# A change to a kernel

A Trainium2 kernel in Tile. Each change is traced through the code before it is run; then its result is given, and at the end why.

## The inputs

From the reference program:

~~~python
kernel_name = 'mk_decoder_preln_d2_seqx_r8_1c85c8'
~~~

The reference program's inputs, by name, type and shape:

~~~text
x: float32 [16, 128, 256]
ctx_2048: float32 [16, 128, 256]
mask_1xSxS2_ff0: float32 [1, 128, 128]
L0_attn_W_Q: float32 [16, 256, 128]
L0_attn_W_K: float32 [16, 256, 128]
L0_attn_W_V: float32 [16, 256, 128]
L0_attn_W_O: float32 [16, 128, 256]
L0_attn_b_Q: float32 [16, 128]
L0_attn_b_K: float32 [16, 128]
L0_attn_b_V: float32 [16, 128]
L0_attn_b_O: float32 [256]
L0_xattn_time_decay: float32 [256]
L0_xattn_time_first: float32 [256]
L0_ffn_router_w: float32 [16, 256]
L0_ffn_w_gate: float32 [16, 256, 176]
L0_ffn_w_up: float32 [16, 256, 176]
L0_ffn_w_down: float32 [16, 176, 256]
L0_ffn_sh_gate: float32 [256, 704]
L0_ffn_sh_up: float32 [256, 704]
L0_ffn_sh_down: float32 [704, 256]
L0_ffn_sh_gate_w: float32 [256, 1]
L1_attn_g_q: float32 [256]
L1_attn_Wq: float32 [256, 256]
L1_attn_bq: float32 [256]
L1_attn_g_kv: float32 [256]
L1_attn_Wkv: float32 [256, 512]
L1_attn_bkv: float32 [512]
L1_attn_g_head: float32 [16]
L1_attn_Wo: float32 [256, 256]
L1_attn_bo: float32 [256]
L1_xattn_Wq: float32 [256, 2048]
L1_xattn_bq: float32 [2048]
L1_xattn_Wk: float32 [256, 512]
L1_xattn_bk: float32 [512]
L1_xattn_Wv: float32 [256, 512]
L1_xattn_bv: float32 [512]
L1_xattn_Wo: float32 [2048, 256]
L1_xattn_qn_w: float32 [128]
L1_xattn_kn_w: float32 [128]
L1_ffn_w_gate: float32 [832, 256]
L1_ffn_w_up: float32 [832, 256]
L1_ffn_w_down: float32 [256, 832]
~~~

## The kernel

This version passes the check below. Parts that the changes do not touch are left out, as marked.

~~~python
import math
from contextlib import ExitStack
import concourse.bass as bass
import concourse.tile as tile
from concourse import mybir
from concourse.masks import make_identity
from concourse._compat import with_exitstack
F32 = mybir.dt.float32
BF16 = mybir.dt.bfloat16
I32 = mybir.dt.int32
AF = mybir.ActivationFunctionType
ALU = mybir.AluOpType
AX = mybir.AxisListType
PSUM = bass.MemoryType.PSUM
P = 128
B = 16
S = 128
D = 256
NK = D // P
G = 4
NG = B // G
GT = G * S
H = 16
DH = 128
HD1 = 16
NKV = 4
E = 16
TOPK = 4
IMOE = 176
HR, HO = IMOE - P, P // 2
WE = 2 * P + HO + HR
CAP = B * S
ROWS = E * CAP
NTILES = B * TOPK + E - 1
ISH = 704
SHJ = (ISH + P - 1) // P
IFF = 832
FFJ = (IFF + P - 1) // P
LN_EPS = 1e-5
ATT_EPS = 1.1920928955078125e-07
RMS_EPS = 1e-6
Q_EPS = 1e-5
IGNORE = -100000.0
NEG = -1e38
MAGIC = 12582912.0
RSQ = 1.0 / math.sqrt(DH)
@with_exitstack
def decoder(ctx, tc, a, out):
    nc = tc.nc
    V, A, PE, GP = nc.vector, nc.scalar, nc.tensor, nc.gpsimd
    const = ctx.enter_context(tc.tile_pool(name="const", bufs=1))
    pools, accstack = {}, ExitStack()
    ctx.enter_context(accstack)
    def openacc():
        pools["acc"] = accstack.enter_context(tc.tile_pool(name="acc", bufs=1, space=PSUM, reuse_waits="tile"))
    openacc()
    def ps4(name, pool="main"):
        return pools[pool].tile([P, 4, P], F32, tag="ps", name=name)
    def ps1(name, pool="main"):
        return pools[pool].tile([P, 512], F32, tag="ps", name=name)
    def vector_load(name, shape, pool=const, eng=nc.scalar):
        t = pool.tile(list(shape), F32, tag=name, name=name)
        eng.dma_start(t, a[name])
        return t
    xg = [const.tile([P, G, D], F32, tag=f"x{g}", name=f"x{g}") for g in range(NG)]
    xt = [xg[b // G][:, b % G, :] for b in range(B)]
    def load_x(g, ts=(0, G)):
        lo, hi = ts
        nc.sync.dma_start(xg[g][:, lo:hi], a["x"][g * G + lo : g * G + hi].rearrange("t s d -> s t d"))
# ... lines 70 to 72 left out
    w0 = w0stack.enter_context(tc.tile_pool(name="w0", bufs=1, reuse_waits="tile"))
    wq = w0.tile([P, NK, H, DH], F32, name="wq")
    wk = w0.tile([P, NK, H, DH], F32, name="wk")
    wv = w0.tile([P, NK, H, DH], F32, name="wv")
    wo = w0.tile([P, H, D], F32, name="wo")
# ... lines 78 to 82 left out
        hs = slice(4 * r, 4 * r + 4)
# ... lines 84 to 89 left out
    ident = const.tile([P, P], F32, name="ident")
    make_identity(nc, ident)
    ident_b = const.tile([P, P], BF16, name="ident_b")
    GP.tensor_copy(ident_b, ident)
    ones = const.tile([P, P], F32, name="ones")
    V.memset(ones, 1.0)
    zeros_b = const.tile([1, 2 * D], BF16, name="zeros_b")
    V.memset(zeros_b, 0.0)
    mhalf = const.tile([P, 2 * H], F32, name="mhalf")
    GP.memset(mhalf, -0.5)
    ET, SPE = mybir.EngineType.PE, mybir.EngineType.SP
    tdecay = vector_load("L0_xattn_time_decay", [P, NK])
    tfirst = vector_load("L0_xattn_time_first", [P, NK])
    def power(v, n):
        power.last = GP.tensor_tensor(v, v, mhalf[:, :n], ALU.pow).ins
    def norm_stats(pool, g, n=G):
        st = pool.tile([P, G, 6], F32, tag="bnst", name="bnst")
        mv = pool.tile([P, G, 2], F32, tag="bnmv", name="bnmv")
        r = pool.tile([P, G], F32, tag="rstd", name="rstd")
        for t in range(G):
            V.bn_stats(st[:, t, :], xt[g * G + t])
            V.bn_aggr(mv[:, t, :], st[:, t, :])
            if (t + 1) % n == 0:
                ts = slice(t + 1 - n, t + 1)
                V.tensor_scalar_add(r[:, ts], mv[:, ts, 1], LN_EPS)
                power(r[:, ts], n)
        return mv, r
    def norm_rows(pool, g, mv, scale):
        hs = []
        for t in range(G):
            h = pool.tile([P, D], F32, tag="hrow", name="hrow", bufs=G)
            V.tensor_scalar(h, xt[g * G + t], mv[:, t, 0:1], scale[:, t : t + 1], ALU.subtract, ALU.mult)
            hs.append(h)
        return hs
    def norm_T(hs, dst, psum):
        pts = [ps4("lnT", psum) for _ in range(NK)]
        for t in range(G):
            for k in range(NK):
                PE.transpose(pts[k][:, t, :], hs[t][:, k * P : (k + 1) * P], ident)
        for k in range(NK):
            nc.any.tensor_copy(dst(k), pts[k])
    def by_tiles(hT, k):
        return hT[:, k, :].rearrange("p (t s) -> p t s", t=G)
    def rows_accumulator(name):
        return pools["acc"].tile([P, G, D], F32, tag="acc", name=name)
    def heads_out(acc, t, zT, w, h0, last):
        for i in range(4):
            ins = PE.matmul(
                acc[:, t, :], zT[:, i, :], w[:, h0 + i, :], start=h0 == 0 and i == 0 and t % 2 == 0,
                stop=last and i == 3, skip_group_check=True,
            )
        return ins.ins
    def last_dim(v, n):
        return v.unsqueeze(len(v.shape)).to_broadcast(list(v.shape) + [n])
    def softmax(pool, sc, p):
        nmax = pool.tile([P, 4], F32, tag="nmax", name="nmax", bufs=3)
        softmax.last = V.tensor_reduce(nmax, sc, AX.X, ALU.max, negate=True).ins
        rs = pool.tile([P, 4], F32, tag="rsum", name="rsum", bufs=4)
        for i in range(4):
            A.activation(p[:, i, :], sc[:, i, :], AF.Exp, bias=nmax[:, i : i + 1], accum_out=rs[:, i : i + 1])
        return rs
    def normalised(p, rs):
        V.reciprocal(rs, rs)
        V.tensor_tensor(p, p, last_dim(rs, S), ALU.mult)
    def heads_T(pool, p):
        pt = ps4("pT")
        for i in range(4):
            PE.transpose(pt[:, i, :], p[:, i, :], ident)
        pT = pool.tile([P, 4, S], F32, tag="probT", name="probT", bufs=2)
        nc.any.tensor_copy(pT, pt)
        return pT
    def pipeline(n, stages):
        for step in range(n + max(lag for _, lag in stages)):
            for f, lag in stages:
                if 0 <= step - lag < n:
                    f(step - lag)
    NQ = H // 4
    def place(u):
        return u // (NQ * G), u // G % NQ, u % G
    SP = S + 1
    rt = ctx.enter_context(tc.tile_pool(name="rt", bufs=1, side="right", reuse_waits="tile"))
    wkvstack = ExitStack()
    wkp = wkvstack.enter_context(tc.tile_pool(name="wkv", bufs=1, side="right", reuse_waits="tile"))
    def flat(v):
        return v.rearrange("p t s -> p (t s)")
    wpad = []
    def wkv_setup():
        wneg = wkp.tile([P, NK], F32, name="wneg")
        A.activation(wneg, tdecay, AF.Exp)
        V.tensor_scalar_mul(wneg, wneg, -1.0)
        for k in range(NK):
            w = wkp.tile([P, G, SP], F32, tag=f"wpad{k}", name=f"wpad{k}")
            GP.tensor_copy(w, last_dim(wneg[:, k : k + 1], SP).to_broadcast([P, G, SP]))
            GP.memset(w[:, :, 0:1], NEG)
            wpad.append(w)
        return wneg
    behind = []
    UNIT, SMALL = 15, 3
    def take(steps, credit, unit=UNIT):
        credit += unit
        while steps and credit > 0:
            cost = next(steps[0], None)
            if cost is None:
                steps.pop(0)
            else:
                credit -= cost
        return min(credit, 0)
    def wkv(g, psum):
# ... lines 198 to 202 left out
        kp = [wkp.tile([P, G, SP], F32, tag=f"kp{k}", name=f"kp{k}") for k in range(NK)]
        yield 3
        hs = norm_rows(wkp, g, mv, rstd)
# ... lines 206 to 209 left out
        for k in range(NK):
            def padded(tag, first):
                r = wkp.tile([P, G, SP], F32, tag=tag, name=tag)
                if first is not None:
                    GP.memset(r[:, :, 0:1], first)
                return r, r[:, :, :S], r[:, :, 1:]
            def plain(tag):
                return wkp.tile([P, G, S], F32, tag=tag, name=tag)
# ... lines 218 to 267 left out
    dram = ctx.enter_context(tc.tile_pool(name="dram", bufs=1, space=bass.MemoryType.DRAM))
    hs = dram.tile([ROWS, D], F32, name="hs")
    idx = rt.tile([P, B, TOPK], I32, name="idx")
    wts = rt.tile([P, B, TOPK], F32, name="wts")
    sg = rt.tile([P, B], F32, name="sg")
    upto = rt.tile([P, B + 1, E], F32, name="upto")
# ... lines 274 to 276 left out
    def some_scatters(n, after=None):
        for f, t, k in scatters[:n]:
            with tc.issue_after(after) if after else ExitStack():
                f(t, k)
        del scatters[:n]
    def route_setup():
        rw = wkp.tile([P, NK, E + 1], F32, name="rw")
        nc.scalar.dma_start(rw, a["L0_ffn_router"].rearrange("(k p) e -> p k e", p=P))
        notfirst = wkp.tile([P, G, E], F32, name="notfirst")
        GP.memset(notfirst, 1.0)
        GP.memset(notfirst[:, :, 0:1], 0.0)
        before = wkp.tile([P, P], BF16, name="before")
# ... lines 289 to 292 left out
        ones_b = wkp.tile([P, P], BF16, name="ones_b")
        GP.memset(ones_b, 1.0)
        kth = wkp.tile([P, TOPK], F32, name="kth")
        for k in range(TOPK):
            GP.memset(kth[:, k : k + 1], float(k + 1))
        first = wkp.tile([P, E], F32, name="first")
        GP.iota(first, pattern=[[CAP, E]], base=0, channel_multiplier=0, allow_small_or_imprecise_dtypes=True)
        GP.memset(upto[:, 0, :], 0.0)
        rc.update(rw=rw, notfirst=notfirst, before=before, ones_b=ones_b, kth=kth, first=first)
        pid = rt.tile([P, 1], F32, name="pid")
        GP.iota(pid, pattern=[[0, 1]], base=0, channel_multiplier=1, allow_small_or_imprecise_dtypes=True)
        jrow = rt.tile([P, P], F32, name="jrow")
        GP.iota(jrow, pattern=[[1, P]], base=0, channel_multiplier=0, allow_small_or_imprecise_dtypes=True)
        vals = rt.tile([P, 2, 2], F32, name="vals")
        start_ = rt.tile([P, 1], F32, name="start")
# ... lines 308 to 312 left out
        onehot = rt.tile([P, 2, E], F32, name="onehot")
        tie = rt.tile([P, 2], F32, name="tie")
# ... lines 315 to 318 left out
        rc.update(jrow=jrow, vals=vals, start=start_, onehot=onehot, tie=tie)
        zero = wkp.tile([P, 2 * D], F32, name="zero")
# ... lines 321 to 326 left out
    def route(g, psum):
# ... lines 328 to 330 left out
        def small(tag, shape, dt=F32):
            return wkp.tile(list(shape), dt, tag=tag, name=tag)
        tiles = slice(g * G, (g + 1) * G)
        mv, rstd = norm_stats(wkp, g)
        hg = rt.tile([P, G, D], F32, tag="hg", name="hg")
# ... lines 336 to 339 left out
        hT = rt.tile([P, NK, GT], F32, tag=f"hT{g}", name=f"hT{g}")
# ... lines 341 to 344 left out
        plg = pools[psum].tile([P, G, 32], F32, tag="ps", name="plg")
# ... lines 346 to 380 left out
        def count(src):
            V.tensor_tensor_scan(
                rank.rearrange("p t e -> p (t e)"), rc["notfirst"].rearrange("p t e -> p (t e)"),
                src.rearrange("p t e -> p (t e)"), 0.0, ALU.mult, ALU.add,
            )
# ... lines 386 to 403 left out
        pc = pools[psum].tile([P, 2, G, E], F32, tag="ps", name="pcnt")
# ... lines 405 to 419 left out
        both = small("both", [P, G, TOPK, E])
        def over_k(v):
            return v.unsqueeze(2).to_broadcast([P, G, TOPK, E])
# ... lines 423 to 432 left out
        def scatter(t, k):
            b = g * G + t
            ins = GP.indirect_dma_start(
                hs[:, :], bass.IndirectOffsetOnAxis(ap=idx[:, b, k : k + 1], axis=0), hg[:, t, :], None,
            ).ins
            tc.declare_no_dep(ins, group="hs", reason="no two tokens of an expert have one place")
            tc.add_to_no_dep_group("hs", ins)
# ... lines 440 to 443 left out
    def wkv_and_route(g, psum):
        yield from wkv(g, psum)
        yield from route(g, psum)
    psum0 = ExitStack()
    for name, n in (("main", 4), ("side", 2)):
        pools[name] = psum0.enter_context(tc.tile_pool(name=f"ps_{name}", bufs=n, space=PSUM, reuse_waits="tile"))
    with tc.tile_pool(name="l0", bufs=2, reuse_waits="tile") as wk0:
        hTs, qTs, kTs, live, accs, norms = {}, {}, {}, {}, {}, {}
        side, last_pool, credit = [], [], [0]
        bo_row = wk0.tile([P, D], F32, name="bo_row", bufs=1)
        def bias_rows():
            pb = ps1("pbo", "side")
            for k in range(NK):
                PE.transpose(pb[:, k * P : (k + 1) * P], bO[:, k : k + 1].to_broadcast([P, P]), ident)
            V.tensor_copy(bo_row, pb[:, :D])
        def norm0(g, part):
            if part == 0:
                norms[g] = norm_stats(wk0, g, G if g else G // 2)
            elif part == 1:
                norms[g] = norm_rows(wk0, g, *norms[g])
            else:
                hTs[g] = wk0.tile([P, NK, GT], F32, tag="hT", name="hT")
                norm_T(norms.pop(g), lambda k: by_tiles(hTs[g], k), "side")
        def add_bias(g):
            GP.tensor_tensor(xg[g], xg[g], bo_row.unsqueeze(1).to_broadcast([P, G, D]), ALU.add)
        def project(g, hq, i):
            h = 4 * hq + i
            for w, bias, dst, tag in ((wq, bQ, qTs, "qT"), (wk, bK, kTs, "kT")):
                pj = ps1("proj")
                for k in range(NK):
                    PE.matmul(pj, w[:, k, h, :], hTs[g][:, k, :], start=k == 0, stop=k == NK - 1)
                r = wk0.tile([P, GT], F32, tag=tag, name=tag, bufs=8)
                A.activation(r, pj, AF.Identity, bias=bias[:, h : h + 1])
                dst[g, hq, i] = r
        def scores(u):
# ... lines 479 to 483 left out
            sc = wk0.tile([P, 4, S], F32, tag="sc", name="sc", bufs=3)
# ... lines 485 to 495 left out
            v = wk0.tile([P, 4, DH], F32, tag="v", name="v", bufs=4)
# ... lines 497 to 499 left out
        def ahead(u):
            g, hq, t = place(u)
            if hq == NQ - 2 and t < 3 and g + 1 < NG:
                with tc.issue_after(softmax.last):
                    norm0(g + 1, t)
            if hq == 0 and t == 2:
                add_bias(g)
            if (u // G + 1) < NG * NQ:
                project(*place(u + G)[:2], t)
        def turn(u):
            p, v = live[u]
            live[u] = heads_T(wk0, p), v
        def values(u):
            g, hq, t = place(u)
            pT, v = live.pop(u)
            pz = ps4("z")
            for i in range(4):
                PE.matmul(pz[:, i, :], v[:, i, :], pT[:, i, :], start=True, stop=True)
            zT = wk0.tile([P, 4, S], F32, tag="zT", name="zT", bufs=2)
            V.tensor_tensor(zT, pz, last_dim(bV[:, 4 * hq : 4 * hq + 4], S), ALU.add)
            live[u] = zT
        def project_out(u):
            g, hq, t = place(u)
            if u + 4 >= NG * NQ * G:
                between(u + 4)
            if hq == 0 and t == 0:
                accs[g] = rows_accumulator("acc_l0")
            behind[:] = [heads_out(accs[g], t, live.pop(u), wo, 4 * hq, hq == NQ - 1)]
            if hq == NQ - 1 and t % 2 == 1:
                x = xg[g][:, t - 1 : t + 1, :]
                V.tensor_tensor(x, x, accs[g][:, t - 1 : t + 1, :], ALU.add)
                if t == G - 1:
                    side.append(wkv_and_route(g, "side" if g + 1 < NG else "main"))
        def between(u):
            some_scatters(2 if u < NG * NQ * G - 4 else 4, last_pool[0])
            with tc.issue_after(softmax.last):
                credit[0] = take(side, credit[0], 20)
        for part in range(3):
# ... lines 538 to 552 left out
    tps = psum1.enter_context(tc.tile_pool(name="tps", bufs=4, space=PSUM, reuse_waits="tile"))
    for name, n, bufs in (("acc", "acc1", 1), ("main", "ps1", 2)):
        pools[name] = psum2.enter_context(
            tc.tile_pool(name=n, bufs=bufs, space=PSUM, side="right", reuse_waits="tile")
        )
    qp = ctx.enter_context(tc.tile_pool(name="ternary", bufs=1, reuse_waits="tile"))
    moestack = ExitStack()
    shstack = ExitStack()
    mp = moestack.enter_context(tc.tile_pool(name="moe", bufs=3, reuse_waits="tile"))
    shp = shstack.enter_context(tc.tile_pool(name="shared", bufs=1, reuse_waits="tile"))
    wsh = shp.tile([P, 2 * NK * ISH + SHJ * D], F32, name="wsh")
    wsg = wsh[:, : NK * ISH].rearrange("p (k i) -> p k i", k=NK)
    wsu = wsh[:, NK * ISH : 2 * NK * ISH].rearrange("p (k i) -> p k i", k=NK)
    wsd = wsh[:, 2 * NK * ISH :].rearrange("p (j d) -> p j d", d=D)
    nc.sync.dma_start(wsg, a["L0_ffn_sh_gate"].rearrange("(k p) i -> p k i", p=P))
    nc.sync.dma_start(wsu, a["L0_ffn_sh_up"].rearrange("(k p) i -> p k i", p=P))
    nfull, HP, HT = ISH // P, P // 2, GT // 2
    assert ISH - nfull * P == HP
    nc.sync.dma_start(wsd[:, :nfull, :], a["L0_ffn_sh_down"][: nfull * P, :].rearrange("(j p) d -> p j d", p=P))
    for c in range(2):
        nc.sync.dma_start(wsd[c * HP : (c + 1) * HP, nfull, :], a["L0_ffn_sh_down"][nfull * P :, :])
    wd = mp.tile([P, E, 2, D], F32, name="wd", bufs=1)
    wdown = a["L0_ffn_w_down"].rearrange("e p d -> p e d")
    nc.sync.dma_start(wd[:, :, 0, :], wdown[:P])
    nc.sync.dma_start(wd[:HR, :, 1, :], wdown[P:])
    acts, saccs, last_pe = {}, {}, []
    def sh_hidden(u):
        g, j = divmod(u, SHJ)
        cols = slice(j * P, min((j + 1) * P, ISH))
        n = GT if j < nfull else HT
        pg, pu = tps.tile([P, GT], F32, tag="t", name="pg"), tps.tile([P, GT], F32, tag="t", name="pu")
        for w, d in ((wsg, pg), (wsu, pu)):
            for k in range(NK):
                for c in range(GT // n):
                    ins = PE.matmul(
                        d[c * HP : c * HP + cols.stop - cols.start, :n], w[:, k, cols],
                        routed_T[g][:, k, c * n : (c + 1) * n], start=k == 0, stop=k == NK - 1,
                    )
        last_pe[:] = [ins.ins]
        s = shp.tile([P, GT], F32, tag="silu", name="silu", bufs=2)
        A.activation(s[:, :n], pg[:, :n], AF.Silu)
        act = shp.tile([P, GT], F32, tag="act", name="act", bufs=3)
        sh_hidden.last = V.tensor_tensor(act[:, :n], s[:, :n], pu[:, :n], ALU.mult).ins
        acts[u] = act
    def sh_down(u):
        g, j = divmod(u, SHJ)
        if j == 0:
            saccs[g] = rows_accumulator("acc_sh")
        acc, act = saccs[g], acts.pop(u)
        for t in range(G) if j < nfull else (0, 2, 1, 3):
            r, at = (slice(0, P), t) if j < nfull else (slice(t // 2 * HP, (t // 2 + 1) * HP), t % 2)
            with tc.issue_after(sh_down.last) if j == 0 and t % 2 else ExitStack():
                sh_down.last = PE.matmul(
                    acc[:, t, :], act[r, at * S : (at + 1) * S], wsd[r, j, :], start=j == 0 and t % 2 == 0,
                    stop=j == SHJ - 1, skip_group_check=True,
                ).ins
        if j == SHJ - 1:
            for t in range(G):
                b = g * G + t
                V.scalar_tensor_tensor(xt[b], acc[:, t, :], sg[:, b : b + 1], xt[b], ALU.mult, ALU.add)
    why = "the map holds each of its candidates once"
    NB = 8
    held, where, live, wes = {}, {}, {}, {}
    def fetch(j):
        row = nc.values_load(
            tmapT[0:1, 1, j : j + 1], engines=[SPE], min_val=0, max_val=ROWS - P, skip_runtime_bounds_check_because=why,
        )
        where[j] = row
        e = nc.values_load(
            tmapT[0:1, 0, j : j + 1], engines=[SPE], min_val=0, max_val=E - 1, skip_runtime_bounds_check_because=why,
        )
        wes[j] = mp.tile([P, NK, WE], F32, tag="we", name="we", bufs=4)
        nc.sync.dma_start(
            wes[j].rearrange("p k i -> p (k i)"), a["L0_ffn_w_in"][bass.ds(e, 1)].rearrange("e p i -> (e p) i"),
        )
        hx = mp.tile([P, D], F32, tag="hx", name="hx", bufs=4)
        ins = nc.sync.dma_start(hx, hs[bass.ds(row, P), :]).ins
        tc.declare_no_dep(ins, group="stores", reason="each tile has rows of its own")
        tc.add_to_no_dep_group("fetches", ins)
        live[j] = hx
    tmapT = rt.tile([1, 2, P], I32, name="tmapT")
    def tile_map():
        per = rt.tile([P, 2, B], F32, name="per")
        for h in range(2):
            sel = mp.tile([P, B, E], F32, tag="ey", name="sel")
# ... lines 638 to 642 left out
        key = rt.tile([P, 2], F32, name="key")
        V.tensor_reduce(key, per, AX.X, ALU.add)
        V.scalar_tensor_tensor(key, key, 2.0 * P, rc["tie"], ALU.mult, ALU.add)
        diag = mp.tile([P, 2, P], F32, tag="hxT", name="diag")
# ... lines 647 to 650 left out
        with tc.issue_after(behind[0]):
            for h in range(2):
                PE.matmul(pkey[:, h * P : (h + 1) * P], ones, diag[:, h, :], start=True, stop=True)
        yield UNIT
        for h in range(2):
            lower = mp.tile([P, 2 * P], F32, tag="hx", name="lower", bufs=4)
# ... lines 657 to 671 left out
    def map_and_first():
        yield from tile_map()
        while scatters:
            yield UNIT
        for j in range(2):
            fetch(j)
    steps = [tail, map_and_first()]
    def advance(u):
        behind[:] = last_pe
        with tc.issue_after(sh_hidden.last):
            advance.credit = take(steps, advance.credit, 10 if u % SHJ == 0 else 17)
        if u == 0:
            advance.power = power.last
        if u >= 2:
            some_scatters(4, advance.power)
    advance.credit = 0
    pipeline(NG * SHJ, [(sh_hidden, 0), (sh_down, 1), (advance, 0)])
    assert not steps and not scatters
    wkvstack.close()
    shstack.close()
    c1 = ctx.enter_context(tc.tile_pool(name="c1", bufs=1, side="right", reuse_waits="tile"))
    xa = ctx.enter_context(tc.tile_pool(name="xa", bufs=1, side="right", reuse_waits="tile"))
    big = ctx.enter_context(tc.tile_pool(name="big", bufs=1, side="right", reuse_waits="tile"))
    wbig = big.tile([P, 2 * NK * NKV * DH + NK * H * DH + H * D], F32, name="wbig")
    raws = [wbig[:, i * FFJ * D : (i + 1) * FFJ * D] for i in range(3)]
    chores = []
    def load(t, src):
        chores.append(lambda: nc.sync.dma_start(t, src))
    def constant(name, shape, src=None):
        t = c1.tile(list(shape), F32, tag=name, name=name)
        load(t, a[name] if src is None else src)
        return t
    def broadcast_load(name, n):
        return constant(name, [P, n], a[name].partition_broadcast(P))
    def by_rows(name):
        return a[name].rearrange("(k p) n -> p k n", p=P)
# ... lines 708 to 721 left out
    def to_shifted(src, scale, lo, hi, eng):
        eng.tensor_scalar(src, src, scale, MAGIC, ALU.mult, ALU.add)
        return eng.tensor_scalar(src, src, MAGIC + hi, MAGIC + lo, ALU.min, ALU.max).ins
    def to_ints(dst, src, scale, lo, hi, eng):
        ins = to_shifted(src, scale, lo, hi, eng)
        A.activation(dst, src, AF.Copy, bias=-MAGIC)
        return ins
    wq3 = {}
    def ternary(name, shape, loads):
        n = shape[1] * shape[2]
        got = {}
        def fetch_():
            w = got["raw"] = raws.pop()
            loads(w[:, :n].rearrange("p (k n) -> p k n", k=shape[1]))
        def sums_(i):
            if i == 0:
                got["part"] = qp.tile([P, 4], F32, tag=f"{name}s", name=f"{name}s")
            with tc.issue_after(softmax.last):
                V.tensor_reduce(
                    got["part"][:, i : i + 1], got["raw"][:, i * n // 4 : (i + 1) * n // 4], AX.X, ALU.add,
                    apply_absolute_value=True,
                )
        def mean_():
            pm = ps1("wsum", "wide")
            PE.matmul(pm[:, 0:4], ones, got["part"], start=True, stop=True)
            mean = qp.tile([P, 1], F32, tag=f"{name}m", name=f"{name}m")
            V.tensor_reduce(mean, pm[:, 0:4], AX.X, ALU.add)
            V.tensor_scalar(mean, mean, 1.0 / (IFF * D), Q_EPS, ALU.mult, ALU.max)
            inv = qp.tile([P, 1], F32, tag=f"{name}i", name=f"{name}i")
            V.reciprocal(inv, mean)
            w = qp.tile(list(shape), BF16, tag=name, name=name)
            got["inv"] = inv
            wq3[name] = w, mean
        def ints_(i):
            if i < 4:
                to_shifted(got["raw"][:, i * n // 4 : (i + 1) * n // 4], got["inv"], -1.0, 1.0, GP)
            if i > 0:
                at = slice((i - 1) * n // 4, i * n // 4)
                with tc.issue_after(inner.last):
                    A.activation(
                        wq3[name][0].rearrange("p k n -> p (k n)")[:, at], got["raw"][:, at], AF.Copy, bias=-MAGIC,
                    )
        def spaced(f, i):
            return [lambda: f(i), *nothing * 2]
        nothing = [lambda: None]
# ... lines 767 to 772 left out
    def down_loads(w):
        nlast = IFF - (FFJ - 1) * P
        GP.memset(w[:, FFJ - 1, :], 0.0)
        src = a["L1_ffn_w_downT"]
        nc.sync.dma_start(w[:, : FFJ - 1, :], src[: (FFJ - 1) * P, :].rearrange("(j p) d -> p j d", p=P))
        nc.sync.dma_start(w[:nlast, FFJ - 1, :], src[(FFJ - 1) * P :, :])
    ternary("wgq", [P, NK, IFF], lambda w: nc.sync.dma_start(w, by_rows("L1_ffn_w_gateT")))
    ternary("wuq", [P, NK, IFF], lambda w: nc.sync.dma_start(w, by_rows("L1_ffn_w_upT")))
    ternary("wdq", [P, FFJ, D], down_loads)
    psum2.close()
    pools["wide"] = ctx.enter_context(tc.tile_pool(name="wide", bufs=4, space=PSUM, side="right", reuse_waits="tile"))
    def turn_in(j):
        hx = live[j]
        pt = tps.tile([P, NK, P], F32, tag="t", name="pht")
        for k in range(NK):
            PE.transpose(pt[:, k, :], hx[:, k * P : (k + 1) * P], ident)
        hT = mp.tile([P, NK, P], F32, tag="hxT", name="hxT")
        A.copy(hT, pt)
        live[j] = hT
    def inner(j):
        if j % NB == 0:
# ... lines 794 to 796 left out
            )
            for i, v in enumerate(vals):
                held[j + i] = v
        hT = live[j]
        pg, we = tps.tile([P, 3, P], F32, tag="t", name="pgu"), wes.pop(j)
        for i, n in ((0, P), (1, P), (2, HO + HR)):
            for k in range(NK):
                PE.matmul(pg[:n, i, :], we[:, k, i * P : i * P + n], hT[:, k, :], start=k == 0, stop=k == NK - 1)
        s = mp.tile([P, 2, P], F32, tag="esilu", name="esilu", bufs=2)
        A.activation(s[:, 0, :], pg[:, 0, :], AF.Silu)
        inner.last = A.activation(s[:HR, 1, :], pg[:HR, 2, :], AF.Silu).ins
        act = mp.tile([P, 2, P], F32, tag="eact", name="eact")
        V.tensor_tensor(act[:, 0, :], s[:, 0, :], pg[:, 1, :], ALU.mult)
        softmax.last = V.tensor_tensor(act[:HR, 1, :], s[:HR, 1, :], pg[HO : HO + HR, 2, :], ALU.mult).ins
        live[j] = act
    def outer(j):
        aT = live.pop(j)
        py = tps.tile([P, D], F32, tag="t", name="pey")
        for k, n in ((0, P), (1, HR)):
            ins = PE.matmul(
                py, aT[:n, k, :], wd[:n, bass.ds(held[j], 1), k, :].rearrange("p e d -> p (e d)"),
                start=k == 0, stop=k == 1,
            )
        last_pe[:] = [ins.ins]
        y = mp.tile([P, D], F32, tag="ey", name="ey")
        nc.any.tensor_copy(y, py)
        ins = nc.sync.dma_start(hs[bass.ds(where[j], P), :], y).ins
        for group in ("stores", "fetches", "gathers"):
            tc.declare_no_dep(ins, group=group, reason="each tile has rows of its own")
        tc.add_to_no_dep_group("stores", ins)
    U = B * NKV
    def flat2(v):
        return v.rearrange("p k n -> p (k n)")
    moments, rows = {}, {}
    def behind_maxima():
        return tc.issue_after(softmax.last) if softmax.last else ExitStack()
    def row_stats(b):
        st = xa.tile([P, 6], F32, tag="bnst", name="bnst", bufs=2)
        mv = xa.tile([P, 2], F32, tag="bnmv", name="bnmv", bufs=6)
        V.bn_stats(st, xt[b])
        V.bn_aggr(mv, st)
        r = xa.tile([P, 1], F32, tag="rstd", name="rstd", bufs=6)
        V.tensor_scalar_add(r, mv[:, 1:2], LN_EPS)
        power(r, 1)
        moments[b] = mv, r
    def row_norm(b):
        mv, r = moments.pop(b)
        h = xa.tile([P, D], F32, tag="hrow", name="hrow", bufs=4)
        with behind_maxima():
            V.tensor_scalar(h, xt[b], mv[:, 0:1], r, ALU.subtract, ALU.mult)
        return h
    def rows_T(h, name, hT=None):
        pt = ps1(name, "wide")
        for k in range(NK):
            PE.transpose(pt[:, k * S : (k + 1) * S], h[:, k * P : (k + 1) * P], ident)
        if hT is None:
            hT = xa.tile([P, NK, S], F32, tag=name, name=name, bufs=2)
        A.copy(flat2(hT), pt[:, :D])
        return hT
    gh = xa.tile([P, 1], F32, name="gh")
# ... lines 857 to 859 left out
    def scaled(w, k, g):
        with tc.issue_after(softmax.last):
            V.tensor_scalar_mul(w[:, k, :], w[:, k, :], g[:, k : k + 1])
    for k in range(NK):
        for w, g in ((wq1, gq1), (wkv1, gkv1)):
            chores.extend([lambda w=w, k=k, g=g: scaled(w, k, g)])
    def prepared():
        V.tensor_tensor(gh, gh, gh, ALU.mult)
        V.tensor_scalar_mul(gh, gh, 1.0 / math.sqrt(HD1))
        for i in range(4):
            V.tensor_tensor(gh, gh, ident[:, 32 * i + HD1 : 32 * i + HD1 + 1], ALU.add)
    spread, vaug = [], []
    for tag in ("hT3", "hg"):
        r = rt.tile([P, 2 * H, 32], F32, tag=tag, name="spread")
# ... lines 874 to 876 left out
    for i in range(2):
        r = xa.tile([P, H, 32], F32, tag=f"vaug{i}", name=f"vaug{i}")
# ... lines 879 to 881 left out
    def by_heads(v):
        return v.rearrange("p (h d) -> p h d", d=HD1)
    def sa_scale(c):
        mv, r = moments[c]
        ms = xa.tile([P, 1], F32, tag="ms", name="ms", bufs=2)
        with behind_maxima():
            V.tensor_scalar(ms, mv[:, 1:2], r, r, ALU.mult, ALU.mult)
        V.tensor_scalar_add(ms, ms, ATT_EPS)
        power(ms, 1)
        rows[c] = ms
    def sa_rows(c):
        with behind_maxima():
            V.tensor_tensor(moments[c][1], moments[c][1], rows[c], ALU.mult)
        rows[c] = row_norm(c)
    def sa_norm_T(c):
        hT1[c] = rows_T(rows.pop(c), "hT1")
    def sa_project(c):
# ... lines 899 to 903 left out
        r = xa.tile([P, 2 * D], F32, tag="qk", name="qk", bufs=2)
# ... lines 905 to 907 left out
        sq = xa.tile([P, 2 * H, HD1], F32, tag="sq1", name="sq1", bufs=1)
        A.activation(sq.rearrange("p h d -> p (h d)"), r, AF.Square)
        ss = xa.tile([P, 2 * H], F32, tag="ss1", name="ss1", bufs=2)
# ... lines 911 to 914 left out
    def turned(c, o, name):
        pt = ps4(name, "wide")
        for j in range(4):
            PE.transpose(pt[:, j, :], spread[c % 2][:, o + 4 * j : o + 4 * j + 4, :].rearrange("p h d -> p (h d)"), ident)
        return pt
    def sa_split(c):
        with tc.issue_after(softmax.late or softmax.last):
            V.tensor_tensor(
                spread[c % 2][:, :, :HD1], by_heads(qk1.pop(c)), last_dim(sums1.pop(c), HD1), ALU.mult,
            )
        pqT = turned(c, 0, "pqT")
        qT = xa.tile([P, 4, S], F32, tag="qT1", name="qT1", bufs=2)
        A.activation(qT, pqT, AF.Copy, scale=gh)
        pkT = turned(c, H, "pkT1")
        kT = xa.tile([P, 4, S], F32, tag="kT1", name="kT1", bufs=2)
        A.copy(kT, pkT)
        heads1[c] = qT, kT
    def sa_scores(c):
        qT, kT = heads1[c]
        ps = [ps4("sc1", "wide") for _ in range(4)]
        for j in range(4):
            for i in range(4):
                r = slice(32 * i, 32 * i + HD1)
                PE.matmul(ps[i][:, j, :], qT[r, j, :], kT[r, j, :], start=True, stop=True)
        nm = xa.tile([P, 4, 4], F32, tag="nm", name="nm", bufs=2)
        for i in range(4):
            V.tensor_reduce(nm[:, i, :], ps[i], AX.X, ALU.max, negate=True)
        V.tensor_copy(spread[c % 2][:, :H, HD1].rearrange("p (c i) -> p i c", i=4), nm)
    def sa_again(c):
        pq2 = turned(c, 0, "pq2T")
        q2T = xa.tile([P, 4, S], F32, tag="q2T", name="q2T")
        A.activation(q2T, pq2, AF.Copy, scale=gh)
        live1[c] = q2T
    def sa_exponents(c):
        q2T, (_, kT) = live1.pop(c), heads1.pop(c)
        ps = [ps4("scT", "wide") for _ in range(4)]
        for j in range(4):
            for i in range(4):
                r = slice(32 * i, 32 * i + 32)
                PE.matmul(ps[i][:, j, :], kT[r, j, :], q2T[r, j, :], start=True, stop=True)
        live1[c] = []
        for i in range(4):
            p = xa.tile([P, 4, S], F32, tag="probT1", name="probT1", bufs=4)
            A.activation(p, ps[i], AF.Exp)
            live1[c].append(p)
    def sa_values(c):
        ps, pz = live1.pop(c), ps4("zsT", "wide")
        for j in range(4):
            for i in range(4):
                PE.matmul(
                    pz[32 * i : 32 * i + 32, j, :], vaug[c % 2][:, 4 * j + i, :], ps[i][:, j, :],
                    start=True, stop=True,
                )
        z = xa.tile([P, 4, S], F32, tag="zsT", name="zsT")
        A.copy(z, pz)
        live1[c] = z
    def sa_back(c):
        zs, pz = live1.pop(c), ps4("zq", "wide")
        for j in range(4):
            PE.transpose(pz[:, j, :], zs[:, j, :], ident)
        heads_ = pz.rearrange("p c (i d) -> p (c i) d", d=32)
        rs = xa.tile([P, H], F32, tag="rs1", name="rs1", bufs=2)
        V.reciprocal(rs, heads_[:, :, HD1])
        z = xa.tile([P, H, HD1], F32, tag="z1", name="z1")
        V.tensor_tensor(z, heads_[:, :, :HD1], last_dim(rs, HD1), ALU.mult)
        live1[c] = z.rearrange("p h d -> p (h d)")
        GP.tensor_tensor(xt[c], xt[c], bo1, ALU.add)
    def sa_out_T(c):
        live1[c] = rows_T(live1[c], "z1T")
    def sa_out(c):
        zT = live1.pop(c)
        py = ps1("py1", "wide")
        for k in range(NK):
            PE.matmul(py[:, :D], zT[:, k, :], wo1[:, k, :], start=k == 0, stop=k == NK - 1)
        V.tensor_tensor(xt[c], xt[c], py[:, :D], ALU.add)
    early = ([(sa_out_T, 3)], [(sa_exponents, 4)], [(sa_values, 4)], [(sa_back, 4), (sa_norm_T, 6)])
    late = ([(sa_project, 5), (sa_again, 4), (sa_out, 3)], [], [], [(sa_scores, 5)])
    last = ([(row_stats, 6)], [(sa_scale, 6)], [(sa_rows, 6), (sa_split, 5)], [])
    apart = {}
    def pieces(table, u):
        b, n = divmod(u, NKV)
        for f, ahead in table[n]:
            if 0 <= b + ahead < B - apart.get(f, 0):
                f(b + ahead)
    backs = {}
    def back_rows(b, ks=range(TOPK)):
        if 0 in ks:
            backs[b] = rt.tile([P, TOPK, D], F32, tag=f"hT{b % 2}", name="back")
        r = backs[b]
        for k in ks:
            ins = GP.indirect_dma_start(
                r[:, k, :], None, hs[:, :], bass.IndirectOffsetOnAxis(ap=idx[:, b, k : k + 1], axis=0),
            ).ins
            tc.add_to_no_dep_group("gathers", ins)
    def back_sums(b):
        r = backs.pop(b)
        with tc.issue_after(softmax.last):
            for k in range(TOPK):
                V.scalar_tensor_tensor(xt[b], r[:, k, :], wts[:, b, k : k + 1], xt[b], ALU.mult, ALU.add)
    LAG, FIRST, APART = 5, 36, 2
    GATHER = TOPK + E - 1 + LAG + 2
    LEAD = 6 * NKV
    def beside(s):
        for _ in range(3):
            if s >= 1 and chores:
                chores.pop(0)()
        if s == FIRST + 6:
            assert not chores
            prepared()
        b, r = divmod(s - GATHER, TOPK)
        if r == 0 and 0 <= b < B - 2:
            back_rows(b)
        b, r = divmod(s - GATHER - 6, TOPK)
        if r == 0 and 0 <= b < B:
            back_sums(b)
        u, r = divmod(s - FIRST, APART)
        if r == 0 and 0 <= u < LEAD:
            u -= LEAD
            for table in (early, late, last):
                pieces(table, u)
            for f, b, at in first_pieces:
                if u == at:
                    f(b)
        i, r = divmod(s - FIRST - 8, 3)
        if r == 0 and 0 <= i < len(last_weights):
            nc.sync.dma_start(*last_weights[i])
    wkvx = wbig[:, : 2 * NK * NKV * DH].rearrange("p (w k n) -> p w k n", w=2, k=NK)
    wqx = wbig[:, 2 * NK * NKV * DH :][:, : NK * H * DH].rearrange("p (n k e) -> p n k e", n=NKV, k=NK)
    wox = wbig[:, 2 * NK * NKV * DH + NK * H * DH :][:, : H * D].rearrange("p (h e) -> p h e", h=H)
    last_weights = [(wkvx[:, j], by_rows(name)) for j, name in enumerate(("L1_xattn_Wk", "L1_xattn_Wv"))]
    for n in range(NKV):
        last_weights.append((wqx[:, n], by_rows("L1_xattn_Wq")[:, :, n * NKV * DH : (n + 1) * NKV * DH]))
# ... lines 1047 to 1049 left out
    hc = rt.tile([P, 2, 2, NK, S], F32, tag="hT2", name="hc")
    hTs, cTs = {}, {}
    def load_context(b):
        cTs[b] = hc[:, 0, b % 2]
        nc.sync.dma_start(cTs[b], a["ctxT"][:, b * S : (b + 1) * S].rearrange("(k p) n -> p k n", p=P))
    def norm_rows_x(b):
        rows[b] = row_norm(b)
    def norm_T_x(b):
        hTs[b] = rows_T(rows.pop(b), "hT", hc[:, 1, b % 2])
    first_pieces = [
        (load_context, 0, -10), (load_context, 1, -9), (row_stats, 0, -8), (norm_rows_x, 0, -7), (norm_T_x, 0, -6),
        (row_stats, 1, -2),
    ]
    softmax.late = None
    with tc.issue_after(sh_down.last):
        with tc.manual_schedule(engines={ET}):
            for s in range(NTILES + LAG):
                for f, lag in ((fetch, 0), (turn_in, 2), (inner, 3), (outer, LAG)):
                    if 0 <= s - lag < NTILES and not (f is fetch and s in where):
                        f(s - lag)
                beside(s)
    moestack.close()
    psum1.close()
    for name, n in (("acc", 1), ("main", 3)):
        pools[name] = ctx.enter_context(tc.tile_pool(name=f"px_{name}", bufs=n, space=PSUM, reuse_waits="tile"))
    xp = ctx.enter_context(tc.tile_pool(name="x1", bufs=1, reuse_waits="tile"))
    qkw = xp.tile([P, 1], F32, name="qkw")
    V.tensor_tensor(qkw, qnw, knw, ALU.mult)
    kraw, kTs, vs, qTs, sqs, sums, rqs, live, accs = ({} for _ in range(9))
    def context_rows(b, w, name):
        pc = ps1(name, "wide")
        for k in range(NK):
            PE.matmul(pc, cTs[b][:, k, :], wkvx[:, w, k, :], start=k == 0, stop=k == NK - 1)
        return pc
    def keys(b):
        pk = context_rows(b, 0, "pk")
        kr = xp.tile([P, NKV, DH], F32, tag="kr", name="kr")
        V.tensor_tensor(flat2(kr), pk, bkx, ALU.add)
        sq = xp.tile([P, NKV, DH], F32, tag="sq", name="ksq", bufs=2)
        A.activation(sq, kr, AF.Square)
        rk = xp.tile([P, NKV], F32, tag="rk", name="rk", bufs=2)
        V.tensor_reduce(rk, sq, AX.X, ALU.add)
        keys.last = V.tensor_scalar(rk, rk, 1.0 / DH, RMS_EPS, ALU.mult, ALU.add).ins
        power(rk, NKV)
        GP.tensor_tensor(kr, kr, last_dim(rk, DH), ALU.mult)
        kraw[b] = kr
    def keys_T(b):
        kr = kraw.pop(b)
        pkT = ps4("pkT", "wide")
        for n in range(NKV):
            PE.transpose(pkT[:, n, :], kr[:, n, :], ident)
        kTs[b] = xp.tile([P, NKV, S], F32, tag="kT", name="kT", bufs=2)
        A.activation(kTs[b], pkT, AF.Copy, scale=qkw)
    def values_in(b):
        pv = context_rows(b, 1, "pv")
        vs[b] = xp.tile([P, NKV, DH], F32, tag="v", name="v", bufs=2)
        A.copy(flat2(vs[b]), pv)
    def project(u):
# ... lines 1108 to 1114 left out
        q = xp.tile([P, 4, S], F32, tag="qT", name="qT", bufs=3)
        with tc.issue_after(keys.last) if u == 0 else ExitStack():
            softmax.late = V.tensor_tensor(q, pj, last_dim(bqx[:, 4 * n : 4 * n + 4], S), ALU.add).ins
        sq = xp.tile([P, 4, S], F32, tag="sq", name="sq", bufs=2)
        A.activation(sq, q, AF.Square)
        qTs[u], sqs[u] = q, sq
    def query_sums(u):
        sq, ps = sqs.pop(u), ps1("ss")
        for i in range(4):
            PE.matmul(ps[32 * i : 32 * i + 32, :S], ones[:, :32], sq[:, i, :], start=True, stop=True)
        r = xp.tile([P, S], F32, tag="ss", name="ss", bufs=2)
        A.copy(r, ps[:, :S])
        sums[u] = ps, r
    def query_norms(u):
        ps, r = sums.pop(u)
        PE.transpose(ps[:, S : 2 * S], r, ident)
        rqs[u] = xp.tile([P, 4], F32, tag="rq", name="rq", bufs=3)
        V.tensor_scalar_add(rqs[u], ps[:, S : 2 * S].rearrange("p (i n) -> p i n", n=32)[:, :, 0], DH * RMS_EPS)
        power(rqs[u], 4)
        query_norms.last = power.last
    def scores(u):
        b, n = divmod(u, NKV)
        q, rq, psc = qTs.pop(u), rqs.pop(u), ps4("sc")
        for i in range(4):
            PE.matmul(psc[:, i, :], q[:, i, :], kTs[b][:, n, :], start=True, stop=True)
        sc = xp.tile([P, 4, S], F32, tag="sc", name="sc", bufs=3)
        for i in range(4):
            V.scalar_tensor_tensor(sc[:, i, :], psc[:, i, :], rq[:, i : i + 1], mask, ALU.mult, ALU.add)
        rs = softmax(xp, sc, sc)
        V.reciprocal(rs, rs)
        GP.tensor_tensor(sc, sc, last_dim(rs, S), ALU.mult)
        live[u] = sc
    def turn(u):
        pt = ps4("pT")
        for i in range(4):
            PE.transpose(pt[:, i, :], live[u][:, i, :], ident)
        pT = xp.tile([P, 4, S], F32, tag="probT", name="probT", bufs=2)
        nc.any.tensor_copy(pT, pt)
        live[u] = pT
    def values(u):
        b, n = divmod(u, NKV)
        pz = ps4("z")
        PE.matmul(
            pz.rearrange("p h q -> p (h q)"), vs[b][:, n, :], live[u].rearrange("p h q -> p (h q)"),
            start=True, stop=True,
        )
        zT = xp.tile([P, 4, S], F32, tag="zT", name="zT", bufs=2)
        A.activation(zT, pz, AF.Identity, bias=bvx[:, n : n + 1])
        live[u] = zT
# ... lines 1164 to 1176 left out
    def act_quant(src, n, tag, peaks=None, parts=None):
        step = xp.tile([P, 1], F32, tag=f"{tag}st", name=f"{tag}st", bufs=2)
# ... lines 1179 to 1183 left out
        sc = xp.tile([P, 1], F32, tag=f"{tag}sc", name=f"{tag}sc", bufs=2)
        V.reciprocal(sc, step)
        q = xp.tile([P, n], BF16, tag=f"{tag}q", name=f"{tag}q")
# ... lines 1187 to 1189 left out
    def transposed(q, n, tag, parts=None):
        nj = (n + P - 1) // P
        pq = pools["wide"].tile([P, nj, P], BF16, tag="ps", name=f"{tag}pT")
        qT = xp.tile([P, nj, P], BF16, tag=f"{tag}T", name=f"{tag}T")
        for lo, hi in parts or ((0, n),):
            for j in range(lo // P, (hi + P - 1) // P):
                m = min(P, n - j * P)
                PE.transpose(pq[:m, j, :], q[:, j * P : j * P + m], ident_b)
            nc.any.tensor_copy(qT[:, lo // P : hi // P, :], pq[:, lo // P : hi // P, :])
            if hi % P:
                nc.any.tensor_copy(qT[: hi % P, hi // P, :], pq[: hi % P, hi // P, :])
        return qT
    half = IFF // 2
    first, second, hidden, peaks = {}, {}, {}, {}
    def parts(b):
        return ((0, FFJ // 2 * P), (FFJ // 2 * P, IFF)) if b == B - 1 else None
    def ff_start(b):
        first[b] = act_quant(row_norm(b), D, "xq")
    def ff_first_T(b):
        xq, dx = first[b]
        hg = xp.tile([P, 1], F32, tag="hgst", name="hgst", bufs=2)
        V.tensor_scalar(hg, dx, wq3["wgq"][1], 0.5, ALU.mult, ALU.mult)
        gu = xp.tile([P, 1], F32, tag="gust", name="gust", bufs=2)
        V.tensor_scalar(gu, dx, wq3["wuq"][1], hg, ALU.mult, ALU.mult)
        first[b] = transposed(xq, D, "xq"), hg, gu
        hidden[b] = xp.tile([P, IFF], F32, tag="hh", name="hh")
    def ff_inner(b, c):
        xqT, hg, gu = first[b]
        cols = slice(c * half, (c + 1) * half)
        pg, pu = ps1("pg", "wide"), ps1("pu", "wide")
# ... lines 1220 to 1222 left out
        s = xp.tile([P, half], F32, tag="s", name="s", bufs=2)
# ... lines 1224 to 1227 left out
        if b >= B - 2:
            if c == 0:
                peaks[b] = xp.tile([P, 2], F32, tag="peaks", name="peaks", bufs=2)
# ... lines 1231 to 1235 left out
    def ff_ints(b):
        second[b] = act_quant(hidden.pop(b), IFF, "hq", peaks.get(b), parts(b))
    def ff_second_T(b):
        hq, dh = second[b]
        second[b] = transposed(hq, IFF, "hq", parts(b)), dh
    def ff_outer(b):
        hqT, dh = second.pop(b)
        py = ps1("py", "wide")
        for j in range(FFJ):
            m = min(P, IFF - j * P)
            PE.matmul(py[:, :D], hqT[:m, j, :], wq3["wdq"][0][:m, j, :], start=j == 0, stop=j == FFJ - 1)
        dd = xp.tile([P, 1], F32, tag="dd", name="dd", bufs=2)
        V.tensor_tensor(dd, dh, wq3["wdq"][1], ALU.mult)
        o = xp.tile([P, D], F32, tag="o", name="o", bufs=2)
        V.scalar_tensor_tensor(o, py[:, :D], dd, xt[b], ALU.mult, ALU.add)
        nc.sync.dma_start(out[b], o)
    def inner0(b):
        ff_inner(b, 0)
    def inner1(b):
        ff_inner(b, 1)
    for n, more in enumerate((
        [(load_context, 2), (norm_rows_x, 1), (keys_T, 1), (ff_first_T, -2), (ff_second_T, -3)],
        [(norm_T_x, 1), (inner0, -2), (ff_outer, -3)],
        [(values_in, 1), (inner1, -2)],
        [(row_stats, 2), (ff_start, -1)],
    )):
# ... lines 1262 to 1271 left out
    def unit(f, u, step=None):
        if 0 <= u < U:
            f(u)
        for f_, n in ends.get((step, f.__name__), ()):
            f_(B - n)
# ... lines 1277 to 1316 left out
    def columns(v, n):
        return np.ascontiguousarray(v.reshape(n, P).T)
# ... lines 1319 to 1336 left out
def kernel(**inputs):
# ... lines 1338 to 1341 left out
    args = {
        k: nc.dram_tensor(f"in_{k}_dram", v.shape, mybir.dt.from_np(v.dtype), kind="ExternalInput").ap()
        for k, v in arrays.items()
    }
    out = nc.dram_tensor("out_0_dram", (B, S, D), F32, kind="ExternalOutput").ap()
# ... lines 1347 to 1351 left out
~~~

## The check

Each version is built for the chip and then run in the instruction-level simulator with its race detector on. The run must end, and the outputs must be finite and agree with the reference within bounds. A version can fail by a data race, a semaphore race, a deadlock, NaN or inf, wrong values, a read of memory that it has not written, or a refusal by the build. The simulator fills memory that was never written with NaN and refuses most reads of bytes that still belong to an earlier tile. Tile gives a tile its slot at its first write; tiles of one tag take their slots in the order in which the code first writes them, while other ready work may be reordered; a deadlock over slots is found when the kernel is built.

## Change 1, to the kernel above

~~~diff
--- before.py
+++ after.py
@@ -571,10 +571,8 @@
     nc.sync.dma_start(wsd[:, :nfull, :], a["L0_ffn_sh_down"][: nfull * P, :].rearrange("(j p) d -> p j d", p=P))
     for c in range(2):
         nc.sync.dma_start(wsd[c * HP : (c + 1) * HP, nfull, :], a["L0_ffn_sh_down"][nfull * P :, :])
-    wd = mp.tile([P, E, 2, D], F32, name="wd", bufs=1)
-    wdown = a["L0_ffn_w_down"].rearrange("e p d -> p e d")
-    nc.sync.dma_start(wd[:, :, 0, :], wdown[:P])
-    nc.sync.dma_start(wd[:HR, :, 1, :], wdown[P:])
+    wd = mp.tile([P, E, D], F32, name="wd", bufs=1)
+    nc.sync.dma_start(wd, a["L0_ffn_w_down"][:, :P].rearrange("e p d -> p e d"))
     acts, saccs, last_pe = {}, {}, []
     def sh_hidden(u):
         g, j = divmod(u, SHJ)
@@ -612,7 +610,7 @@
                 V.scalar_tensor_tensor(xt[b], acc[:, t, :], sg[:, b : b + 1], xt[b], ALU.mult, ALU.add)
     why = "the map holds each of its candidates once"
     NB = 8
-    held, where, live, wes = {}, {}, {}, {}
+    held, where, live, wes, wds = {}, {}, {}, {}, {}
     def fetch(j):
         row = nc.values_load(
             tmapT[0:1, 1, j : j + 1], engines=[SPE], min_val=0, max_val=ROWS - P, skip_runtime_bounds_check_because=why,
@@ -625,6 +623,9 @@
         nc.sync.dma_start(
             wes[j].rearrange("p k i -> p (k i)"), a["L0_ffn_w_in"][bass.ds(e, 1)].rearrange("e p i -> (e p) i"),
         )
+        r = j % 2 * HO
+        wds[j] = mp.tile([P, D], F32, tag="wd2", name="wd2", bufs=7)
+        nc.sync.dma_start(wds[j][r : r + HR], a["L0_ffn_w_down"][bass.ds(e, 1), P:].rearrange("e p d -> (e p) d"))
         hx = mp.tile([P, D], F32, tag="hx", name="hx", bufs=4)
         ins = nc.sync.dma_start(hx, hs[bass.ds(row, P), :]).ins
         tc.declare_no_dep(ins, group="stores", reason="each tile has rows of its own")
@@ -805,25 +806,34 @@
         s = mp.tile([P, 2, P], F32, tag="esilu", name="esilu", bufs=2)
         A.activation(s[:, 0, :], pg[:, 0, :], AF.Silu)
         inner.last = A.activation(s[:HR, 1, :], pg[:HR, 2, :], AF.Silu).ins
-        act = mp.tile([P, 2, P], F32, tag="eact", name="eact")
+        act = mp.tile([P, 2, P], F32, tag="eact", name="eact", bufs=4)
         V.tensor_tensor(act[:, 0, :], s[:, 0, :], pg[:, 1, :], ALU.mult)
-        softmax.last = V.tensor_tensor(act[:HR, 1, :], s[:HR, 1, :], pg[HO : HO + HR, 2, :], ALU.mult).ins
+        r = j % 2 * HO
+        softmax.last = V.tensor_tensor(act[r : r + HR, 1, :], s[:HR, 1, :], pg[HO : HO + HR, 2, :], ALU.mult).ins
         live[j] = act
     def outer(j):
-        aT = live.pop(j)
-        py = tps.tile([P, D], F32, tag="t", name="pey")
+        if j % 2 == 0 and j < NTILES - 1:
+            return
+        js = range(j - j % 2, j + 1)
+        py = tps.tile([P, 2, D], F32, tag="t", name="pey")
         for k, n in ((0, P), (1, HR)):
-            ins = PE.matmul(
-                py, aT[:n, k, :], wd[:n, bass.ds(held[j], 1), k, :].rearrange("p e d -> p (e d)"),
-                start=k == 0, stop=k == 1,
-            )
+            for i, j in enumerate(js):
+                r = j % 2 * HO if k else 0
+                ins = PE.matmul(
+                    py[:, i, :], live[j][r : r + n, k, :],
+                    wds.pop(j)[r : r + n] if k else wd[:, bass.ds(held[j], 1), :].rearrange("p e d -> p (e d)"),
+                    start=k == i == 0, stop=k == 1, skip_group_check=True,
+                )
         last_pe[:] = [ins.ins]
-        y = mp.tile([P, D], F32, tag="ey", name="ey")
-        nc.any.tensor_copy(y, py)
-        ins = nc.sync.dma_start(hs[bass.ds(where[j], P), :], y).ins
-        for group in ("stores", "fetches", "gathers"):
-            tc.declare_no_dep(ins, group=group, reason="each tile has rows of its own")
-        tc.add_to_no_dep_group("stores", ins)
+        y = mp.tile([P, 2, D], F32, tag="ey", name="ey")
+        n = len(js)
+        nc.any.tensor_copy(y[:, :n, :], py[:, :n, :])
+        for i, j in enumerate(js):
+            live.pop(j)
+            ins = nc.sync.dma_start(hs[bass.ds(where[j], P), :], y[:, i, :]).ins
+            for group in ("stores", "fetches", "gathers"):
+                tc.declare_no_dep(ins, group=group, reason="each tile has rows of its own")
+            tc.add_to_no_dep_group("stores", ins)
     U = B * NKV
     def flat2(v):
         return v.rearrange("p k n -> p (k n)")
@@ -1011,7 +1021,7 @@
         with tc.issue_after(softmax.last):
             for k in range(TOPK):
                 V.scalar_tensor_tensor(xt[b], r[:, k, :], wts[:, b, k : k + 1], xt[b], ALU.mult, ALU.add)
-    LAG, FIRST, APART = 5, 36, 2
+    LAG, FIRST, APART = 6, 36, 2
     GATHER = TOPK + E - 1 + LAG + 2
     LEAD = 6 * NKV
     def beside(s):
@@ -1064,7 +1074,7 @@
     with tc.issue_after(sh_down.last):
         with tc.manual_schedule(engines={ET}):
             for s in range(NTILES + LAG):
-                for f, lag in ((fetch, 0), (turn_in, 2), (inner, 3), (outer, LAG)):
+                for f, lag in ((fetch, 0), (turn_in, 2), (inner, 3), (outer, LAG - 1)):
                     if 0 <= s - lag < NTILES and not (f is fetch and s in where):
                         f(s - lag)
                 beside(s)
~~~

### Trace

1. Hunks in order.
- `wd` shrinks from [P, E, 2, D] to [P, E, D], loaded by one DMA of rows `:P`; the `wd[:HR, :, 1, :]` load goes.
- New dict `wds`.
- `fetch`: new tag "wd2" in `mp`, [P, D] fp32, bufs=7, rows `r : r + HR` loaded on the sync queue, r = 0 or 64.
- `inner`: "eact" goes from 3 to 4 slots; the remainder product is written to `act[r : r + HR, 1, :]`.
- `outer`: works on pairs; `py` (tag "t", PSUM) and `y` (tag "ey") become [P, 2, D]; four matmuls, one copy, two stores.
- `LAG` 5 to 6, so `GATHER` 26 to 27.
- The main loop runs 85 steps, `outer` at lag `LAG - 1` = 5.

2. Constants: HR = 48, HO = 64, NTILES = 64 + 15 = 79, j = 0..78. `outer(j)` is called at s = j + 5, as before, and returns for even j < 78. Pair (0,1) runs at s = 6, (38,39) at s = 44, (76,77) at s = 82. For j = 78, `js = range(78, 79)`, run at s = 83 with n = 1. Every tile is covered once.

3. Who writes what the matmuls read? For j = 0, r = 0: `wds[0][0:48]` is loaded, `act[0:48, 1]` written, and both read at k = 1. For j = 1, r = 64: `wds[1][64:112]`, `act[64:112, 1]`, the same rows read. At k = 0, r = 0 and n = 128, `act[:, 0, :]` and all of `wd` are written. The source `w_down[e, 128:176]` has 48 rows. The copy takes `py[:, :n, :]` only, so for j = 78 the unwritten `py[:, 1, :]` is not read. No unwritten byte is read.

4. Is the `e` right? `wds[j]` uses the SP register from `tmapT[0:1, 0, j]`, the one that selects `w_in`. `held[j]` is loaded in lines left out of `inner`; it is needed one step later for even j and the dict is not popped. The register count cannot be formed from the printed lines.

5. Legality of the vector write: inputs `s[:HR]` (SBUF, partition 0) and `pg[64:112]` (PSUM), output SBUF from partition 64. One SBUF input and one PSUM input, so the rule on two SBUF inputs in different quadrants does not apply. The output starts on a quadrant edge with 48 partitions, the same span that the instruction reads from PSUM. The matmul operands both start at partition 64, a legal row position, and the output starts at partition 0.

6. PSUM flags. `py` is 2 × 256 × 4 = 2048 bytes a partition, one bank. The order written is: M1 (k0,i0) start=True, columns 0..255; M2 (k0,i1) start=False, columns 256..511; M3 (k1,i0), M4 (k1,i1), no start. The Trainium skill, "PSUM — Partial Sum Buffer", states that a first matmul clears the written-bits of the whole bank on the quadrants written. M1 writes 128 partitions, so all four quadrants clear. M2 finds clear bits and overwrites; M3 and M4 add. The loop sits in `tc.manual_schedule(engines={ET})`, and all four write one tile. For j = 78 M1 starts and M3 adds. The sums are right in this order.

7. Slots of "wd2". `wds[j]` is written at step j and freed by the pair's matmuls: s = j + 6 for even j, j + 5 for odd. At s = 6, `fetch(6)` comes before `outer(1)`: tiles 0..6 are live, 7 slots. At s = 7, `fetch(7)` takes the slot of tile 0, freed by M3 of step 6, which needs only earlier work. At s = 44, tiles 38..44 are live, 7 again. The early `fetch(0)`, `fetch(1)` take two slots and wait on nothing new. Seven is exactly enough.

8. Slots of "eact". `inner(j)` runs at s = j + 3. At s = 6, `inner(3)` precedes `outer(1)`: acts 0..3 live, 4 slots. At s = 7, `inner(4)` takes act 0's slot, freed at step 6. At s = 8, acts 2..5 are live. Four suffices. Tag "t" has 4 banks and now gets fewer tiles; each is evacuated by a reader that depends on earlier steps only. "ey" keeps 3 slots and is shared with `sel` [P, 16, 16], 1 KiB; it grows to 2 KiB a slot.

9. Space in `mp`, per partition: `wd` falls by 16 KiB; "wd2" adds 7 KiB, "eact" 1 KiB, "ey" 3 KiB. The net is 5 KiB less.

10. Gathers against stores of `hs`. Stores carry `declare_no_dep` against "gathers", which could leave a gather reading rows not yet stored. Before: `outer(j)` at j + 5, GATHER = 26, `back_rows(b)` at s = 26 + 4b, after stores of j ≤ 21 + 4b. After: `back_rows(b)` at s = 27 + 4b, which is odd, so the last pair ran at s = 26 + 4b, j = 21 + 4b. For b = 0 that is j ≤ 21, for b = 13 j ≤ 73. The set of stores traced before each gather is unchanged. The gathers declare no exemption themselves, so they still depend on those stores. The gathers for the last two b are issued in lines left out. `back_sums(b)` moves to s = 33 + 4b; within the loop to s = 84 it reaches b = 12 (s = 81). Before, s = 32 + 4b ≤ 83 also reached b = 12.

11. Readers of `xt[b]` after `back_sums(b)`. The pieces run at s = 36 + 2u', u = u' − 24. `row_stats` at n = 0 takes c = b + 6: c = 0 at s = 36, after `back_sums(0)` at s = 33; c = 1 at s = 44 after 37; c = 5 at s = 76 after 53. The last piece, u' = 23, is at s = 82, and s = 84 gives u' = 24, excluded. The slot of tag `hT{b % 2}` for `back_rows(b + 2)` at 35 + 4b is freed by `back_sums(b)` at 33 + 4b. The order holds.

12. Neighbours on TensorE: M3 and M4 are adjacent. M3 contracts over partitions 0..47, row position 0; M4 over 64..111, row position 64. Both write the one bank of `py`, on all 128 partitions, in different columns. The Trainium skill, "TensorE: Matmul & The Clock Gate", states that matmuls on different row groups run concurrently, starting a few ns apart. The PSUM page states that different row tiles must not access one bank at the same time, that software has to synchronise them, and that disjoint columns do not help. Tile gives two TensorE instructions on one PSUM tile queue order only, which is not enough for the row tiles of M3 and M4 in one bank; a safe form is a PSUM tile for each row tile.

13. Does any line separate M3 and M4? M4 waits for `act` 1 and `wds[1]`, both produced steps earlier and unrelated to M3's completion. `skip_group_check=True` concerns the accumulation flags. The passing code avoids this case: `sh_down` orders its half-row matmuls `(0, 2, 1, 3)`, so that adjacent ones on rows 0..63 and 64..127 land in different banks of `acc` (t = 0 in the first bank, t = 2 in the second). There t = 2 then t = 1 also change bank. `sa_scores` gives each row group its own `ps[i]`. The new code puts both row tiles back to back in one bank, and nothing orders M4's writes after M3's. This happens first at s = 6 and on all 39 pairs.

14. Weighing. Slots, space, written bytes, flags and the gather schedule close. The one fault found is the bank conflict of step 13, present on every schedule because the two matmuls are neighbours on the queue. A refusal by the builder is possible but is not shown by the printed lines. The forecast is a PSUM bank conflict between M3 and M4 of pair (0,1), reported as a data race.

Verdict before the run: it fails with a data race (chance of passing: 27 in 100).

### Result

The version failed with a data race.

~~~text
PsumBankConflict: PSUM bank conflict (core 0): PE WRITE(pey_5460) and the earlier PE WRITE(pey_5460) both use PSUM bank 0, partitions 0-31, and nothing orders them: the earlier instruction is PE instruction #1837 and engine PE is only synchronized with PE instructions through #1820. PSUM collision: two Tensor Engine matmuls from different row tiles (stationary operands at SBUF partitions 0 and 64, tiling mode 64x128) write the same PSUM bank quadrant (partitions 0-127 and 0-127) without ordering. The PE array runs different row tiles of one tiling mode concurrently; on trn2 this is NRT error 1004 (PSUM_COLLISION) at 4 or more fp32 columns per matmul and silently wrong sums at 1-2 columns.
Prior Instruction I-5463 :  PE Matmult out=[dt.float32@pey_5460_set:[[512, 128], [1, 256]]] in=[dt.float32@wd2_5161_set:[[256, 48], [1, 256]], dt.float32@eact_5358_set+128:[[256, 48], [1, 128]]] start_tensor_calc=False stop_tensor_calc=True tile_size=(64, 128) tile_position=(0, 0)  update:S[PE_49]+=3
Current Instruction I-5464 :  PE Matmult wait:S[DMAHW6_49]>=192 out=[dt.float32@pey_5460_set+256:[[512, 128], [1, 256]]] in=[dt.float32@wd2_5173_set+16384:[[256, 48], [1, 256]], dt.float32@eact_5391_set+16512:[[256, 48], [1, 128]]] start_tensor_calc=False stop_tensor_calc=True tile_size=(64, 128) tile_position=(64, 0)  update:S[PE_49]++1
~~~

## Trying a fix

Steps 12 and 13 found this fault. I-5463, tile_position (0, 0), is M3 and I-5464, tile_position (64, 0), is M4; both write `pey_5460` in bank 0, synchronized only through #1820. M3 and M4 can each have their own bank, as `sa_scores` has it for its row tiles; one `pey` tile per `j` supplies that.

~~~diff
--- before.py
+++ after.py
@@ -816,17 +816,17 @@
             return
         js = range(j - j % 2, j + 1)
-        py = tps.tile([P, 2, D], F32, tag="t", name="pey")
+        py = [tps.tile([P, D], F32, tag="t", name="pey") for _ in js]
         for k, n in ((0, P), (1, HR)):
             for i, j in enumerate(js):
                 r = j % 2 * HO if k else 0
                 ins = PE.matmul(
-                    py[:, i, :], live[j][r : r + n, k, :],
+                    py[i], live[j][r : r + n, k, :],
                     wds.pop(j)[r : r + n] if k else wd[:, bass.ds(held[j], 1), :].rearrange("p e d -> p (e d)"),
-                    start=k == i == 0, stop=k == 1, skip_group_check=True,
+                    start=k == 0, stop=k == 1,
                 )
         last_pe[:] = [ins.ins]
         y = mp.tile([P, 2, D], F32, tag="ey", name="ey")
-        n = len(js)
-        nc.any.tensor_copy(y[:, :n, :], py[:, :n, :])
+        for i in range(len(js)):
+            nc.any.tensor_copy(y[:, i, :], py[i])
         for i, j in enumerate(js):
             live.pop(j)
~~~

M3 and M4 now write two banks, and each bank gets its own start at k = 0. A pair step takes four tiles of tag "t", `pht`, `pgu` and two `pey`, which fills its 4 slots; each slot is freed by a reader that needs no later matmul, so no deadlock should follow. A slot's next row tile waits for the copy. A fault hidden behind step 6 remains possible, but a pass is likelier. Chance of passing: 83 in 100.

The patched version passed the check.

The check confirms that a bank for each row tile clears the conflict in the simulator and that 4 slots of tag "t" suffice when the kernel is built; the patched version was not run on a chip. The patch cures the fault and adds no ordering between the two remainder matmuls. It gives up the shared PSUM tile and the one copy for a pair, while `y` stays [P, 2, D]. No other printed place needs the same repair.

## Why change 1 failed

The rule comes from the Trainium skill, "PSUM — Partial Sum Buffer": different row tiles must not write one bank at the same time, and software has to keep them apart. Before the change both remainder operands started at partition 0, and each `j` had its own `py`, so there was one row tile to a bank. A chip would be harmed too: at 256 columns, message and skill page both give error 1004.

The trace in hindsight. The forecast was right. Steps 12 and 13 decided it. The message does not name `j`; pair (0,1) is likely. One side remark is off: step 13 credits the order `(0, 2, 1, 3)` of `sh_down` with keeping its row tiles in different banks, but `t // 2` picks both the rows and the bank, so any order does. The result settles the doubt of step 14: the build did not refuse. The patched version keeps "wd2" at 7 slots, "eact" at 4, the write to `act[64:112, 1, :]`, the wider "ey" and `GATHER` 27, which supports steps 5, 7, 8, 9 and 10 in the check. The single start of step 6 is dropped there, so that sum is not run to an output, and the fewer tiles of tag "t" in step 8 are given back. Steps 4 and 10 rested on left-out lines: the load of `held`, the last two gathers.

To carry over. When a change moves matmul operands to a second start partition, check whether any two matmuls from different row tiles of one tiling mode write the same bank with nothing that orders the later one after the earlier one; separate columns and queue order do not keep them apart.
